# A change to a kernel

A Trainium2 kernel in raw Bass. Each change is traced through the code before it is run; then its result is given, and at the end why.

## The inputs

From the reference program:

~~~python
kernel_name = 'mk_xattn_ffn_d2_seqx_r8_3e7f0e'
~~~

The reference program's inputs, by name, type and shape:

~~~text
x: float32 [16, 128, 256]
ctx_2048: float32 [16, 128, 256]
L0_xattn_ssm_kernel: float32 [16, 256]
L0_xattn_D: float32 [16]
L0_ffn_gate_weight: float32 [16, 256]
L0_ffn_e_score_correction_bias: float32 [16]
L0_ffn_gate_w: float32 [16, 128, 256]
L0_ffn_up_w: float32 [16, 128, 256]
L0_ffn_down_w: float32 [16, 256, 128]
L0_ffn_sh_gate_w: float32 [256, 256]
L0_ffn_sh_up_w: float32 [256, 256]
L0_ffn_sh_down_w: float32 [256, 256]
L1_ffn_Wg: float32 [8, 256]
L1_ffn_W1: float32 [896, 256]
L1_ffn_W2: float32 [256, 896]
L1_ffn_W3: float32 [896, 256]
L1_ffn_A1: float32 [8, 32, 256]
L1_ffn_B1: float32 [8, 896, 32]
L1_ffn_A2: float32 [8, 32, 896]
L1_ffn_B2: float32 [8, 256, 32]
L1_ffn_A3: float32 [8, 32, 256]
L1_ffn_B3: float32 [8, 896, 32]
~~~

## The kernel

This version passes the check below. Parts that the changes do not touch are left out, as marked.

~~~python
import concourse.bass as bass
from concourse import mybir
from contextlib import ExitStack
FP32 = mybir.dt.float32
F32R = mybir.dt.float32r
BF16 = mybir.dt.bfloat16
FP16 = mybir.dt.float16
INT32 = mybir.dt.int32
ALU = mybir.AluOpType
ACT = mybir.ActivationFunctionType
AX = mybir.AxisListType
P = 128
BATCH = 16
SEQ = 128
DIM = 256
TOKENS = BATCH * SEQ
TILES = TOKENS // P
HALVES = DIM // P
EPS = 1e-5
HEADS = 16
HEAD_DIM = 8
CHUNK_B = 8
CHUNKS = BATCH // CHUNK_B
KPAD = 3 * P
KV_SLOTS, CONV_SETS = 3, 2
CONV_ORDER = [(h, c) for c in range(CHUNKS) for h in range(HEADS)]
GROUP_T = 512
TOKEN_GROUPS = TOKENS // GROUP_T
EXPERTS = 16
GROUPS = 4
TOP_GROUPS = 2
TOP_EXPERTS = 4
ROUTED_SCALE = 2.5
SHARED_BLOCKS = 2
FBLOCKS = EXPERTS + SHARED_BLOCKS
MOE_COLS = 3 * DIM
SHARED_STEPS = TOKEN_GROUPS * SHARED_BLOCKS
SHARED_EARLY = 1
# ... lines 39 to 43 left out
ROUTED_PAIRS = (TOKENS * TOP_EXPERTS // P + EXPERTS) // 2
# ... lines 45 to 51 stand in the diff
HOT_TILES = 4
HOT_BLOCKS = TILES // HOT_TILES
# ... lines 54 to 56 left out
CTX_SLOTS = 3
LORA_EXPERTS = 8
RANK = 32
PICKS = 2
# ... lines 61 to 116 left out
def first_phase(nc, memory, a, x_rows, kpad_dram, y_dram, ident, x_sb, bias_sb, norm, w_hi, w_lo, psum, banks):
    stats, meanvar, rstd, minus_half = norm
    PAIRS_T, QUARTERS, Y_PAIRS, X_SLOTS = TILES // 2, 4, 3, 3
    FIRST_HALF, DVE_ROWS = PAIRS_T // CHUNKS, 3
    with ExitStack() as own:
        def sb(name, shape, dt=FP32, **where):
            return own.enter_context(nc.sbuf_tensor(name, shape, dt, **where))
# ... lines 124 to 128 left out
        with nc.sbuf_tensor("kpad", [HEADS, KPAD], FP32) as kpad:
# ... lines 130 to 133 left out
        d_col, warm = sb("d_col", [HEADS, 1]), sb("sigmoid_warm", [P, 1])
    x_hi, x_lo = (memory.enter_context(nc.sbuf_tensor(name, [P, CHUNKS, HALVES, CHUNK_T], F32R))
                  for name in ("moe_x_hi", "moe_x_lo"))
    TOEPLITZ_PARTS = ((0, 2), (2, HEADS // 2), (HEADS // 2, HEADS))
    with ExitStack() as s:
        def sem(name):
            return s.enter_context(nc.semaphore(name))
# ... lines 141 to 148 left out
        hi_split, first_low, lo_split = map(sem, ("hi_split", "first_low", "lo_split"))
        staged = [sem(f"staged{i}") for i in range(STAGES)]
        att_turned, x_added, stats_done, mv_done, rstd_step = map(sem, (
            "att_turned", "x_added", "stats_done", "mv_done", "rstd_step"))
# ... lines 153 to 155 left out
        y_stored = [sem(f"y_stored{i}") for i in range(Y_PAIRS)]
        q_banks = banks[4:8]
        back_banks, turn_bank, logit_bank = [banks[b] for b in (4, 5, 1, 3)], banks[6], banks[7]
        block = s.enter_context(nc.Block())
# ... lines 160 to 521 left out
def pick_first_max(dve_step, nc, values, shape, order, scratch):
    top, hit, top_hit = scratch
    top_wide, top_hit_wide = top.unsqueeze(2).broadcast_to(shape), top_hit.unsqueeze(2).broadcast_to(shape)
    dve_step(nc.vector.reduce_max(top, values, axis=AX.X))
    dve_step(nc.vector.tensor_tensor(hit, values, top_wide, ALU.is_equal))
    dve_step(nc.vector.tensor_tensor(hit, hit, order, ALU.mult))
    dve_step(nc.vector.reduce_max(top_hit, hit, axis=AX.X))
    dve_step(nc.vector.tensor_tensor(hit, hit, top_hit_wide, ALU.is_equal))
    dve_step(nc.vector.scalar_tensor_tensor(values, hit, -BIG, values, ALU.mult, ALU.add))
    return hit
def attention_rstd(nc, norm, tiles, step, n):
    meanvar, rstd, minus_half = norm[1:]
# ... lines 534 to 538 left out
class FirstGroup:
    def __init__(self, sem):
# ... lines 541 to 544 left out
        self.scores_done, self.scores_copied, self.top_done, self.exp_done, self.inverse_done = map(sem, (
            "scores_done", "scores_copied", "top_done", "exp_done", "inverse_done"))
        self.scaled_done, self.att_done, self.x_added, self.stats_done, self.mv_done = map(sem, (
            "scaled_done", "att_done", "x_added", "stats_done", "mv_done"))
        self.rstd_step, self.z_ready, self.turned, self.xt_copied, self.x_hi_done = map(sem, (
# ... lines 550 to 555 stand in the diff
        self.weights = sb("att_weights", [P, TG, HALVES, DIM])
# ... lines 557 to 560 left out
            "att_minus_top", "att_total", "att_inverse"))
# ... lines 562 to 573 stand in the diff
    nc.gpsimd.wait_ge(early.rstd_step, 2 * G + 1)
    nc.gpsimd.tensor_tensor(early.rstd2[:, tiles], early.rstd2[:, tiles], norm[3][:, tiles], ALU.pow)\
      .then_inc(early.rstd_step, 1)
def moe_phase(nc, memory, a, y_dram, slots_dram, ident, x_sb, bias_sb, comb_idx, x_hi, x_lo, w_hi, w_lo, ctx_ring,
              banks, norm, early):
    def sb(name, shape, dt=FP32):
        return memory.enter_context(nc.sbuf_tensor(name, shape, dt))
    T, E, G, PER = TILES, EXPERTS, GROUPS, EXPERTS // GROUPS
# ... lines 582 to 596 stand in the diff
    with ExitStack() as scratch:
        def once(name, shape, dt=FP32):
            return scratch.enter_context(nc.sbuf_tensor(name, shape, dt))
        silu, act = (once(n, [P, 2, GROUP_T]) for n in ("moe_silu", "moe_act"))
# ... lines 601 to 603 left out
        best = once("best", [P, T, 8])
        with ExitStack() as of_groups:
            pair_hi, pair_lo, g_top, g_second, g_score, g_low, g_lost, g_limit, beaten = (
                of_groups.enter_context(nc.sbuf_tensor(n, shape, FP32)) for n, shape in (
# ... lines 608 to 615 stand in the diff
        tile_ends, w_sum = once("tile_ends", [P, 2 * E]), once("w_sum", [P, T])
        picked, slot = once("picked", [P, T, E], BF16), once("slot", [P, T, E])
        slot_best, tile_at = once("slot_best", [P, T, 8]), once("tile_at", [P, T, 8])
        tile_of, lane_of = (once(n, [P, T, 8], FP16) for n in ("tile_of", "lane_of"))
        below, ones = once("below", [P, P], BF16), once("ones", [P, P], BF16)
        lanes, tile_ids = once("lanes", [P, P], FP16), once("tile_ids", [P, ROUTED_TILES], FP16)
        token_ids, expert_ids = once("token_ids", [P, T]), once("expert_ids", [P, E])
# ... lines 623 to 636 stand in the diff
    turn_banks, gu_banks, y_banks, ht_bank, first_bank = banks[0:2], banks[2:4], banks[4:6], banks[6], banks[7]
    w_flat = [w[:, :, :].rearrange("p n c -> p (n c)") for w in (w_hi, w_lo)]
    with ExitStack() as s:
        def sem(name):
            return s.enter_context(nc.semaphore(name))
        order_done, sigmoid_done, step, picked_ready, weights_ready, weights_stored = map(sem, (
            "order_done", "sigmoid_done", "step", "picked_ready", "weights_ready", "weights_stored"))
        gu_done, silu_done, prod_done, hi_done, down_done, out_copied = map(sem, (
            "gu_done", "silu_done", "prod_done", "hi_done", "down_done", "out_copied"))
# ... lines 646 to 654 stand in the diff
        later_lows = sem("later_lows")
        block = s.enter_context(nc.Block())
        def spread(v, block, width):
            return v[:, block * HOT_TILES:(block + 1) * HOT_TILES, 0:TOP_EXPERTS].unsqueeze(3).broadcast_to(
# ... lines 659 to 672 left out
        def _(sp):
            for n in range(SHARED_BLOCKS):
                sp.dma_start(down_w[:, n, :], a["moe_weights"][EXPERTS + n, :, 2 * DIM:3 * DIM]).then_inc(down_loaded, 16)
# ... lines 676 to 681 stand in the diff
            sp.wait_ge(offsets_ready, 1)
            for q in range(ROUTED_PAIRS):
                sp.wait_ge(y_copied, q + 1)
                if q < STAGE_SLOTS:
                    sp.dma_start(lora_stage[:, q, :], lora_unit(a, q)).then_inc(lora_staged, 16)
                if q == STAGE_SLOTS:
                    sp.dma_start(early.gate_sb[:, :, :], a["lora_gate"]).then_inc(early.gate_loaded, 16)
# ... lines 689 to 696 stand in the diff
                sp.wait_ge(early.ctx_loaded[b], 32)
            sp.wait_ge(lora_staged, 16 * STAGE_SLOTS)
            sp.wait_ge(later_lows, 16 * (FBLOCKS - LOWS_EARLY))
        @block.tensor
        def _(pe):
# ... lines 702 to 705 left out
            def shared_down(m):
                n, first, last_one = m % SHARED_BLOCKS, m % 2 == 0, m % 2 == 1
                if m == 0:
                    pe.wait_ge(down_loaded, 16 * SHARED_BLOCKS)
                pe.wait_ge(prod_done, m + 1)
                if first and m >= 2:
                    pe.wait_ge(out_copied, m)
                for t in range(GROUP_T // P):
                    last = nc.tensor.matmul(out_banks[t // 2][:, (t % 2) * DIM:(t % 2 + 1) * DIM],
                                            act[:, m % 2, t * P:(t + 1) * P], down_w[:, n, :],
                                            start=(first and t % 2 == 0), stop=last_one, skip_group_check=True)
                last.then_inc(down_done, 1)
            def slot_ranks():
                pe.wait_ge(order_done, 4)
                pe.wait_ge(picked_ready, 1)
                nc.tensor.matmul(rank_bank[:, 0:T * E], below[:, :], picked[:, :, :], start=True, stop=False,
                                 skip_group_check=True)
# ... lines 723 to 730 left out
            def slot_table(block):
                pe.wait_ge(lane_hit, block + 1)
                for n in range(block * HOT_TILES * TOP_EXPERTS, (block + 1) * HOT_TILES * TOP_EXPERTS):
                    if n % TOP_EXPERTS == 0 and block < HOT_BLOCKS - 1:
                        pe.wait_ge(hot_ready, n // TOP_EXPERTS + 1)
                    elif n % TOP_EXPERTS == 0:
                        pe.wait_ge(last_hot_ready, n // TOP_EXPERTS + 1 - block * HOT_TILES)
# ... lines 738 to 743 stand in the diff
                if m + LAG < SHARED_STEPS:
# ... lines 745 to 755 stand in the diff
                    w_offset[0:1, 2 * q:2 * (q + LOAD_PAIRS)], [mybir.EngineType.PE], min_val=0,
                    max_val=(E - 1) * MOE_COLS,
                    skip_runtime_bounds_check_because="VectorE clamps the expert to 0..E-1 before the offset is made")
                for k in range(LOAD_PAIRS):
                    offset[q + k] = values[2 * k:2 * k + 2]
# ... lines 761 to 832 left out
            def first_logits():
                pe.wait_ge(early.gate_loaded, 16)
                pe.wait_ge(early.xt_copied, 1)
                for k in range(TG):
                    for c in range(HALVES):
                        last = nc.tensor.matmul(first_bank[:, k * LORA_EXPERTS:(k + 1) * LORA_EXPERTS],
# ... lines 839 to 849 stand in the diff
                        load_offsets(n)
                if 3 <= n < ROUTED_PAIRS + 3:
# ... lines 852 to 863 left out
        def _(act_eng):
            def silu_of(m):
                if m >= SHARED_EARLY:
                    act_eng.wait_ge(gu_done, m + 1 - SHARED_EARLY)
                nc.scalar.activation(silu[:, m % 2, :], gate_banks[m % 2][:, :], ACT.Silu).then_inc(silu_done, 1)
            def shared_rows(g):
                act_eng.wait_ge(down_done, SHARED_BLOCKS * (g + 1))
# ... lines 871 to 877 stand in the diff
# ... lines 878 to 884 left out
# ... lines 885 to 895 stand in the diff
                if q >= 2:
                    act_eng.wait_ge(down_done, of_pairs(q - 1))
# ... lines 898 to 905 stand in the diff
                else:
                    act_eng.wait_ge(down_done, SHARED_STEPS)
                nc.scalar.copy(xt_hi[:, q % 2, :], turn_banks[q % 2][:, :]).then_inc(hi_done, 1)
            def y_copy(q):
                act_eng.wait_ge(down_done, of_pairs(q + 1))
# ... lines 911 to 937 left out
            for n in range(STEPS_ROUTED):
# ... lines 939 to 948 left out
                if n == EXP_AT:
# ... lines 950 to 960 stand in the diff
            nc.gpsimd.memset(ones[:, :], 1.0)
            nc.gpsimd.memset(below[:, :], 1.0).then_inc(order_done, 1)
            nc.gpsimd.memset(upto[:, :, :], 1.0).then_inc(order_done, 1)
            pool.wait_ge(order_done, 2)
            nc.gpsimd.affine_select(out=below[:, :], in_=below[:, :], compare_op=ALU.is_gt, fill=0.0,
                                    base=0, pattern=[[1, P]], channel_multiplier=-1)
            pool.wait_ge(order_done, 3)
            nc.gpsimd.affine_select(out=upto[:, :, :], in_=upto[:, :, :], compare_op=ALU.is_ge, fill=0.0,
                                    base=0, pattern=[[1, E], [-1, E]], channel_multiplier=0)
# ... lines 970 to 990 stand in the diff
                nc.gpsimd.indirect_dma_start(
                    out=rows_in[:, i % ROW_SLOTS, :], out_offset=None, in_=y_dram[:, :],
                    in_offset=bass.IndirectOffsetOnAxis(ap=slot_token[:, i:i + 1], axis=0))\
                  .then_inc(gathered[i // 2 % (ROW_SLOTS // 2)], 16)
                if i % 2 == 0:
                    continue
                first = i // 2 - FIRST_GATHERS
# ... lines 998 to 1017 left out
        def _(dve):
            steps = [0]
            def dve_step(ins):
                steps[0] += 1
                ins.then_inc(step, 1)
                dve.wait_ge(step, steps[0])
# ... lines 1024 to 1074 left out
            def shared_product(m):
                dve.wait_ge(silu_done, m + 1)
                if m >= 2:
                    dve.wait_ge(down_done, m - 1)
                nc.vector.tensor_tensor(act[:, m % 2, :], silu[:, m % 2, :], up_banks[m % 2][:, :],
                                        ALU.mult).then_inc(prod_done, 1)
# ... lines 1081 to 1129 left out
            def tile_hots(block):
                nc.vector.tensor_tensor(hot_rows(tile_hot, block), ids(tile_ids, ROUTED_TILES),
                                        spread(tile_of, block, ROUTED_TILES), ALU.is_equal).then_inc(tile_hit, 1)
                if block < HOT_BLOCKS - 1:
                    return
                dve.wait_ge(tile_hit, block + 1)
                for u in range(block * HOT_TILES, (block + 1) * HOT_TILES):
                    rows = slice(u * TOP_EXPERTS, (u + 1) * TOP_EXPERTS)
# ... lines 1138 to 1161 stand in the diff
            shared_product(0)
# ... lines 1163 to 1172 left out
            dve.wait_ge(gu_done, SHARED_STEPS // 2 - SHARED_EARLY)
            lane_hots(0)
            shared_product(4)
            tile_hots(0)
            lane_hots(1)
# ... lines 1178 to 1190 stand in the diff
                    dve.wait_ge(down_done, of_pairs(q - 1))
                nc.vector.tensor_tensor(ht_lo[:, q % 2, :], ht_bank[:, (q % 2) * DIM:(q % 2 + 1) * DIM],
                                        ht_hi[:, q % 2, :].bitcast(FP32), ALU.subtract).then_inc(ht_low, 1)
            def weight_products(q):
                dve.wait_ge(gathered[q % (ROW_SLOTS // 2)], 32 * (2 * q // ROW_SLOTS + 1))
# ... lines 1196 to 1269 left out
            def first_shift():
                logits = first_bank[:, 0:TG * LORA_EXPERTS].rearrange("p (t e) -> p t e", e=LORA_EXPERTS)
                dve.wait_ge(early.logits_done, 1)
                nc.vector.reduce_max(early.prob_sum[:, :], logits, axis=AX.X).then_inc(early.step, 1)
# ... lines 1274 to 1279 stand in the diff
                if n < ROUTED_PAIRS:
# ... lines 1281 to 1299 left out
                if n == INPUT_AT:
# ... lines 1301 to 1307 stand in the diff
    slot = b % CTX_SLOTS
    sp.dma_start(ctx_ring[:, slot, 0:DIM], a["ctx_keys"][b * SEQ:(b + 1) * SEQ, :]).then_inc(loaded, 16)
    sp.dma_start(ctx_ring[:, slot, DIM:].rearrange("p (m t) -> p m t", m=HALVES),
# ... lines 1311 to 1313 left out
TG = 2
GT = TG * P
NG = TILES // TG
# ... lines 1317 to 1323 stand in the diff
W_CHUNK = [LORA_BLOCKS] + list(range(LORA_BLOCKS))
# ... lines 1325 to 1332 left out
def tail_phase(nc, memory, a, stage, slots_dram, out_rows, ident, x_sb, comb_idx, norm, w_hi, w_lo, ctx_ring, banks,
               early):
    stats, meanvar, rstd, minus_half = norm
    def sb(name, shape, dt=FP32):
        return memory.enter_context(nc.sbuf_tensor(name, shape, dt))
    T, E = TILES, LORA_EXPERTS
# ... lines 1339 to 1344 left out
    sb("first_group_place", [P, FIRST_WORDS])
    rows_back, weights, y, scaled, z = early.rows_back, early.weights, early.y, early.scaled, early.z
# ... lines 1347 to 1355 stand in the diff
    t_hi, t_lo = (sb(n, [P, HALVES, GT], F32R) for n in ("t_hi", "t_lo"))
    x_banks, out_banks, term_banks, att_banks = ([banks[b] for b in group] for group in (
        X_BANKS, OUT_BANKS, TERM_BANKS, ATT_BANKS))
    with ExitStack() as s:
        def sem(name):
# ... lines 1361 to 1368 stand in the diff
            early.scores_done, early.top_done, early.exp_done, early.inverse_done, early.scaled_done)
        att_done, x_added, stats_done, mv_done, rstd_step = (
            early.att_done, early.x_added, early.stats_done, early.mv_done, early.rstd_step)
# ... lines 1372 to 1379 stand in the diff
            "first_done", "second_done", "silu_done", "prod_done", "weighted", "both_done", "hi_done", "lo_done",
            "down_done"))
        terms_done = [sem("second_terms_done"), sem("both_terms_done")]
        t_mul, t_sum, t_hi_done, t_lo_done, out_done, out_added = map(sem, (
            "t_mul", "t_sum", "t_hi_done", "t_lo_done", "out_done", "out_added"))
        block = s.enter_context(nc.Block())
# ... lines 1386 to 1415 left out
        def _(pe):
# ... lines 1417 to 1536 left out
            def spread_picks(G):
                if G == 0:
                    pe.wait_ge(ident_cast, 1)
                pe.wait_ge(picks_ready, G + 1)
                for kind in range(PICKS):
                    for half in range(HALVES):
                        for k in range(TG):
                            picked = masks[:, k, kind, half * 4:(half + 1) * 4, :].rearrange("p e r -> p (e r)")
                            cols = slice(half * GT + k * P, half * GT + (k + 1) * P)
                            last = nc.tensor.matmul(att_banks[kind][:, cols], picked, ident_16[:, :], start=True,
                                                    stop=True)
                    last.then_inc(masks_spread, 1)
                if G >= 2:
                    pe.wait_ge(out_added, G - 1)
                for pick in range(PICKS):
                    for k in range(TG):
                        last = nc.tensor.matmul(out_banks[G % 2][:, pick * GT + k * P:pick * GT + (k + 1) * P],
# ... lines 1554 to 1561 stand in the diff
                G = attention_group(S)
                if is_chunk(S) and S >= 1:
                    base(S)
# ... lines 1565 to 1588 left out
        def _(act):
            def high_weights(k):
                if k >= STAGE_SLOTS:
                    act.wait_ge(staged[k % STAGE_SLOTS], 16 * (k // STAGE_SLOTS))
                nc.scalar.copy(w_hi[:, W_CHUNK[k // 2], (k % 2) * W_COLS:(k % 2 + 1) * W_COLS],
                               stage[:, k % STAGE_SLOTS, :]).then_inc(hi_split, 1)
# ... lines 1595 to 1640 left out
            def picks_copies(G):
# ... lines 1642 to 1649 left out
                nc.scalar.copy(rw_sb[:, G % 2, :, :], out_banks[G % 2][:, :].rearrange("p (k t) -> p k t", k=PICKS))\
                  .then_inc(rw_copied, 1)
# ... lines 1652 to 1662 stand in the diff
                if G is not None:
# ... lines 1664 to 1691 left out
        def _(pool):
# ... lines 1693 to 1722 left out
            def terms_sum(g):
                pool.wait_ge(t_mul, 2 * (g + 1))
                nc.gpsimd.tensor_tensor(mix[:, 0, :], mix[:, 0, :], mix[:, 1, :], ALU.add).then_inc(t_sum, 1)
            def x_low_part(G):
# ... lines 1727 to 1734 stand in the diff
                g, n = S // FB, S % FB
# ... lines 1736 to 1756 left out
                if is_chunk(S):
# ... lines 1758 to 1764 stand in the diff
                dve.wait_ge(step, steps[0])
            wide = [P, TG, E]
            def low_weights(k):
                dve.wait_ge(hi_split, k + 1)
# ... lines 1769 to 1829 left out
            def router_shift(G):
                logits = att_banks[0][:, 0:TG * E].rearrange("p (t e) -> p t e", e=E)
                dve.wait_ge(logits_done, G + 1)
                if G >= 1:
                    dve.wait_ge(picks_ready, G)
                dve_step(nc.vector.reduce_max(prob_sum[:, :], logits, axis=AX.X))
                nc.vector.tensor_tensor(probs[:, :, :], logits, prob_sum[:, :].unsqueeze(2).broadcast_to(wide),
# ... lines 1837 to 1865 stand in the diff
                if u == 2:
                    dve.wait_ge(am_lo_pool, 2 * g + 1)
                if u == 3:
                    dve.wait_ge(am_lo_dve, 2 * g + 1)
                dve.wait_ge(masks_copied, PICKS * g + kind + 1)
                a_bank = (att_banks if g else term_banks)[w]
                nc.vector.tensor_tensor(mix[:, w, :], a_bank[:, :], masks_sb[:, g % 2, kind, :], ALU.mult)\
                  .then_inc(am_mul, 1)
# ... lines 1874 to 1898 left out
            def add_out(g):
                tiles = slice(TG * g, TG * g + TG)
                dve.wait_ge(out_done, g + 1)
                nc.vector.tensor_tensor(x_sb[:, tiles, :], x_sb[:, tiles, :],
# ... lines 1903 to 1916 stand in the diff
                of_group = n == 0 and 0 <= g < NG
# ... lines 1918 to 2027 left out
~~~

## The check

Each version is built for the chip and then run in the instruction-level simulator with its race detector on. The run must end, and the outputs must be finite and agree with the reference within bounds. A version can fail by a data race, a semaphore race, a deadlock, NaN or inf, wrong values, a read of memory that it has not written, or a refusal by the build. The simulator fills memory that was never written with NaN and refuses most reads of bytes that still belong to an earlier tile.

## Change 1, to the kernel above

~~~diff
--- before.py
+++ after.py
@@ -45,7 +45,9 @@
 ROUTED_TILES = 2 * ROUTED_PAIRS
 LATE_TILES = ROUTED_TILES - EXPERTS
 FIRST_PAIRS = 12
-SCRATCH_REST = 400
+SCRATCH_REST = 342
+DOWNS_LATE = 2
+EXPERTS_AT = 320
 ROW = DIM + EXPERTS
 ROW_SLOTS, Y_SLOTS = 8, 4
 RANK_STEP = 1
@@ -550,6 +552,8 @@
             "rstd_step", "z_ready", "turned", "xt_copied", "x_hi_done"))
         self.x_low, self.logits_done, self.exp_ready, self.gate_loaded, self.step = map(sem, (
             "x_low", "logits_done", "exp_ready", "gate_loaded", "step"))
+        self.probs_exp, self.order_made = map(sem, ("probs_exp", "order_made"))
+        self.y_stored = [sem(f"y_stored{i}") for i in range(Y_SLOTS)]
     def place(self, sb):
         T = TILES
         self.rows_back = sb("rows_back", [P, ROW_TILES, TOP_EXPERTS * DIM])
@@ -562,12 +566,16 @@
         self.stats2, self.meanvar2, self.rstd2 = sb("stats2", [P, T, 6]), sb("meanvar2", [P, T, 2]), sb("rstd2", [P, T])
         self.gate_sb, self.probs = sb("lora_gate", [P, HALVES, LORA_EXPERTS]), sb("probs", [P, TG, LORA_EXPERTS])
         self.prob_sum = sb("lora_total", [P, TG])
+        self.order, self.hit = sb("lora_order", [P, LORA_EXPERTS]), sb("lora_hit", [P, PICKS, TG, LORA_EXPERTS])
+        self.top, self.top_hit = sb("picked_top", [P, PICKS, TG]), sb("lora_top_hit", [P, TG])
+        self.rw = sb("rw", [P, TG, PICKS])
 FIRST_GATHERS = 19
 ADD_AT, STATS_AT, NORMALIZE_AT, SCORES_AT, COPY_AT, TOP_AT = (
-    {22: 0, 26: 1}, {24: 0, 28: 1}, {27: 0, 31: 1}, {28: 0, 32: 1}, {29: 0, 33: 1}, {29: 0, 33: 1})
-ADD_REST_AT, RSTD_BEHIND = {23: 0, 27: 1}, {28: 0, 32: 1}
+    {22: 0, 26: 1}, {23: 0, 27: 1}, {26: 0, 29: 1}, {27: 0, 30: 1}, {28: 0, 31: 1}, {28: 0, 31: 1})
+ADD_REST_AT, RSTD_BEHIND = {23: 0, 27: 1}, {27: 0, 30: 1}
 EXP_AT, SCALE_AT, OUT_AT, ADD_OUT_AT, INPUT_AT, TURN_INPUT_AT, SPLIT_AT, GATE_AT, SHIFT_AT = (
-    34, 35, 36, 37, 38, 39, 40, 40, 41)
+    32, 33, 34, 35, 36, 37, 38, 38, 39)
+PROBS_AT, PICKS_AT = 41, 41
 def router_rstd(nc, early, norm, G):
     tiles = slice(TG * G, TG * G + TG)
     nc.gpsimd.tensor_scalar_add(early.rstd2[:, tiles], early.meanvar2[:, tiles, 1], EPS).then_inc(early.rstd_step, 1)
@@ -582,15 +590,14 @@
     N_PICKS, h_cols = T * TOP_EXPERTS, 2 * P
     with nc.sbuf_tensor("lane_hot", [P, N_PICKS // 2, P], FP16) as lane_hot:
         pass
-    with nc.sbuf_tensor("reached", [P, LATE_TILES, 2 * E], FP32) as reached:
-        pass
     ht_hi, ht_lo = (sb(n, [P, 2, h_cols], F32R) for n in ("ht_hi", "ht_lo"))
     sl, h = (sb(n, [P, 2, h_cols]) for n in ("routed_silu", "routed_h"))
     y_out = sb("y_out", [P, Y_SLOTS, 2 * DIM])
     with nc.sbuf_tensor("tile_hot", [P, N_PICKS, ROUTED_TILES], FP16) as tile_hot:
         pass
     lora_stage = sb("lora_stage_early", [P, STAGE_SLOTS, W_COLS])
-    is_expert, tile_expert = sb("is_expert", [P, ROUTED_TILES, E], BF16), sb("tile_expert", [P, ROUTED_TILES])
+    is_expert = sb("is_expert", [P, ROUTED_TILES, E], BF16)
+    sb("rest_of_tile_hot", [P, ROUTED_TILES])
     w_offset, slot_token = sb("w_offset", [P, ROUTED_TILES], INT32), sb("slot_token", [P, ROUTED_TILES], INT32)
     row_w, slot_w = sb("row_w", [P, 2, 2, E]), sb("slot_w", [P, 2, 2])
     sb("rest_of_x_lo", [P, 68])
@@ -608,8 +615,9 @@
                     ("pair_hi", [P, T * G, 2]), ("pair_lo", [P, T * G, 2]), ("g_top", [P, T, G]), ("g_second", [P, T, G]),
                     ("g_score", [P, T, G]), ("g_low", [P, T, G]), ("g_lost", [P, T, G]), ("g_limit", [P, T, G]),
                     ("beaten", [P, T, G, G])))
-        per_kind, late_expert, over = (once("per_kind", [P, 2, E, E]), once("late_expert", [P, LATE_TILES]),
-                                       once("over", [P, LATE_TILES]))
+        per_kind, reached = once("per_kind", [P, 2, E, E]), once("reached", [P, 2 * E])
+        expert_at, over, places = (once(n, [P, 1]) for n in ("expert_at", "over", "places"))
+        first_places = once("first_places", [P, 1])
         kinds, kinds_upto, kinds_before = (once(n, [P, 2, E]) for n in ("kinds", "kinds_upto", "kinds_before"))
         ahead, shift_back, later, second_shift, third_shift, tiles_of = (once(n, [P, E]) for n in (
             "ahead", "shift_back", "later", "second_shift", "third_shift", "tiles_of"))
@@ -623,14 +631,15 @@
         thresholds, upto = once("thresholds", [P, T]), once("upto", [P, E, E])
         per_expert = once("per_expert", [P, E, E])
         first_slot, late_base = once("first_slot", [P, E]), once("late_base", [P, E])
-        tile_nums = once("tile_nums", [P, LATE_TILES])
     early.place(sb)
     sb("rest_of_scratch", [P, SCRATCH_REST])
     with nc.sbuf_tensor("lane_hot_late", [P, N_PICKS // 2, P], FP16) as lane_hot_late:
         pass
     rows_in = sb("rows_in", [P, ROW_SLOTS, ROW])
-    with nc.sbuf_tensor("shared_out", [P, 2, GROUP_T // P, DIM], FP32) as shared_out:
+    with nc.sbuf_tensor("shared_out", [P, GROUP_T // P, DIM], FP32) as shared_out_even:
         pass
+    ctx_words = ctx_ring[:, :, :].rearrange("p s c -> p (s c)")
+    shared_outs = shared_out_even[:, :, :], ctx_words[:, 0:GROUP_T // P * DIM].rearrange("p (t d) -> p t d", d=DIM)
     xt_hi, xt_lo = (sb(n, [P, 2, GROUP_T], F32R) for n in ("moe_xt_hi", "moe_xt_lo"))
     gate_banks, up_banks, out_banks = banks[0:2], banks[2:4], banks[4:6]
     rank_bank, table_bank = banks[6], banks[7]
@@ -646,9 +655,9 @@
         x_added, down_loaded = [sem(f"x_added{i}") for i in range(2)], sem("down_loaded")
         ranks_done, tile_hit, hot_ready, last_hot_ready, table_done, offsets_ready, table_ready = map(sem, (
             "ranks_done", "tile_hit", "hot_ready", "last_hot_ready", "table_done", "offsets_ready", "table_ready"))
-        lane_hit = sem("lane_hit")
+        lane_hit, expert_found, experts_spread = map(sem, ("lane_hit", "expert_found", "experts_spread"))
         gathered = [sem(f"gathered{i}") for i in range(ROW_SLOTS // 2)]
-        y_stored = [sem(f"y_stored{i}") for i in range(Y_SLOTS)]
+        y_stored = early.y_stored
         turned, xt_low, w_mul, w_found = map(sem, ("turned", "xt_low", "w_mul", "w_found"))
         h_turned, ht_high, ht_low, y_copied, lora_staged = map(sem, (
             "h_turned", "ht_high", "ht_low", "y_copied", "lora_staged"))
@@ -676,6 +685,7 @@
             sp.wait_ge(weights_ready, 1)
             sp.dma_start(y_dram.rearrange("(t p) d -> p t d", p=P)[:, :, DIM:ROW], weights[:, :, :])\
               .then_inc(weights_stored, 16)
+            sp.wait_ge(x_added[1], 16 * (TOKEN_GROUPS // 2))
             for b in range(CTX_SLOTS):
                 load_ctx(sp, a, ctx_ring, b, early.ctx_loaded[b])
             sp.wait_ge(table_done, HOT_BLOCKS)
@@ -689,8 +699,6 @@
                 sp.dma_start(slots_dram.rearrange("(i p) d -> p i d", p=P)[:, 2 * q:2 * q + 2, :],
                              y_out[:, q % Y_SLOTS, :].rearrange("p (k d) -> p k d", k=2))\
                   .then_inc(y_stored[q % Y_SLOTS], 16)
-            for i in range(Y_SLOTS):
-                sp.wait_ge(y_stored[i], 16 * (ROUTED_PAIRS // Y_SLOTS))
             for i in range(2):
                 sp.wait_ge(x_added[i], 16 * (TOKEN_GROUPS // 2))
             for b in range(CTX_SLOTS):
@@ -738,6 +746,11 @@
                     last = nc.tensor.matmul(table_bank[:, 0:ROUTED_TILES], lane_rows(n), tile_hot[:, n, :],
                                             start=(n == 0), stop=(n == N_PICKS - 1))
                 last.then_inc(table_done, 1)
+            def spread_experts():
+                pe.wait_ge(expert_found, 1)
+                nc.tensor.matmul(rank_bank[:, EXPERTS_AT:EXPERTS_AT + ROUTED_TILES], expert_at[:, :].broadcast_to([P, P]),
+                                 ident[:, 0:ROUTED_TILES], start=True, stop=True, skip_group_check=True)\
+                  .then_inc(experts_spread, 1)
             for m in range(SHARED_EARLY, LAG):
                 shared_gate_up(m)
             for m in range(SHARED_STEPS):
@@ -745,11 +758,13 @@
                     shared_gate_up(m + LAG)
                 if m == RANK_STEP:
                     slot_ranks()
-                if m == SHARED_STEPS - 1:
-                    slot_table(0)
-                shared_down(m)
-            for block in range(1, HOT_BLOCKS):
+                if m < SHARED_STEPS - DOWNS_LATE:
+                    shared_down(m)
+            for block in range(HOT_BLOCKS):
                 slot_table(block)
+            shared_down(SHARED_STEPS - 2)
+            spread_experts()
+            shared_down(SHARED_STEPS - 1)
             offset = {}
             def load_offsets(q):
                 _, values = nc.values_load_multi_w_load_instructions(
@@ -839,11 +854,12 @@
                                                 early.x_t[:, c, k * P:(k + 1) * P], early.gate_sb[:, c, :],
                                                 start=(c == 0), stop=(c == HALVES - 1))
                 last.then_inc(early.logits_done, 1)
-            pe.wait_ge(offsets_ready, 1)
-            load_offsets(0)
             for n in range(STEPS_ROUTED):
                 if n < ROUTED_PAIRS:
                     turn_rows(n)
+                if n == 0:
+                    pe.wait_ge(offsets_ready, 1)
+                    load_offsets(0)
                 if 1 <= n <= ROUTED_PAIRS:
                     gate_up(n - 1)
                     if n % LOAD_PAIRS == 0 and n < ROUTED_PAIRS:
@@ -871,7 +887,7 @@
                 if g >= 2:
                     act_eng.wait_ge(x_added[g % 2], 16 * (g // 2))
                 for o in range(2):
-                    nc.scalar.copy(shared_out[:, g % 2, 2 * o:2 * o + 2, :],
+                    nc.scalar.copy(shared_outs[g % 2][:, 2 * o:2 * o + 2, :],
                                    out_banks[o][:, :].rearrange("p (t d) -> p t d", t=2)).then_inc(out_copied, 1)
             def token_numbers(block):
                 act_eng.wait_ge(tile_hit, block + 1)
@@ -885,11 +901,12 @@
             for m in range(SHARED_STEPS):
                 if m + 1 < SHARED_STEPS:
                     silu_of(m + 1)
-                if m % 2 == 0 and m >= 2:
+                if m in (2, 4):
                     shared_rows(m // 2 - 1)
             act_eng.wait_ge(order_done, 4)
             for block in range(HOT_BLOCKS - 1):
                 token_numbers(block)
+            shared_rows(TOKEN_GROUPS - 2)
             shared_rows(TOKEN_GROUPS - 1)
             def hidden_high(q):
                 act_eng.wait_ge(h_turned, q + 1)
@@ -898,8 +915,7 @@
                 nc.scalar.copy(ht_hi[:, q % 2, :], ht_bank[:, (q % 2) * DIM:(q % 2 + 1) * DIM]).then_inc(ht_high, 1)
             def rows_high(q):
                 if q == 0:
-                    for i in range(2):
-                        act_eng.wait_ge(x_added[i], 16 * (TOKEN_GROUPS // 2))
+                    act_eng.wait_ge(x_added[0], 16 * (TOKEN_GROUPS // 2))
                 act_eng.wait_ge(turned, q + 1)
                 if q >= 2:
                     act_eng.wait_ge(gu_done, of_pairs(q - 1) - SHARED_EARLY)
@@ -950,11 +966,14 @@
                     first_exponentials()
                 if n == SPLIT_AT:
                     first_input_copies()
+                if n == PROBS_AT:
+                    act_eng.wait_ge(early.exp_ready, 1)
+                    nc.scalar.activation(early.probs[:, :, :], early.probs[:, :, :], ACT.Exp).then_inc(early.probs_exp, 1)
         @block.gpsimd
         def _(pool):
             def add_rows(g):
                 pool.wait_ge(out_copied, 2 * (g + 1))
-                nc.gpsimd.dma_start(x_sb[:, 4 * g:4 * g + 4, :], shared_out[:, g % 2, :, :], accum_op=ALU.add)\
+                nc.gpsimd.dma_start(x_sb[:, 4 * g:4 * g + 4, :], shared_outs[g % 2], accum_op=ALU.add)\
                   .then_inc(x_added[g % 2], 16)
             nc.gpsimd.memset(beaten[:, :, :, :], 0.0)
             nc.gpsimd.memset(choice[:, :, E:], 2 * BIG).then_inc(order_done, 1)
@@ -970,21 +989,27 @@
             for out, base, pattern, partition in (
                     (thresholds, 0, [[P, T]], 0), (expert_ids, 0, [[1, E]], 0), (token_ids, 0, [[P, T]], 1),
                     (first_slot, 0, [[P, E]], 0), (late_base, P * (E - 1), [[-P, E]], 0),
-                    (tile_nums, E, [[1, LATE_TILES]], 0), (tile_ids, 0, [[1, ROUTED_TILES]], 0),
+                    (places, 0, [[0, 1]], 1), (first_places, 0, [[0, 1]], 1), (tile_ids, 0, [[1, ROUTED_TILES]], 0),
                     (lanes, 1, [[1, P]], 0)):
                 last = nc.gpsimd.iota(out[:, :], pattern=pattern, base=base, channel_multiplier=partition,
                                       allow_small_or_imprecise_dtypes=True)
             last.then_inc(order_done, 1)
+            pool.wait_ge(order_done, 4)
+            nc.gpsimd.affine_select(out=first_places[:, :], in_=first_places[:, :], compare_op=ALU.is_gt, fill=0.0,
+                                    base=E, pattern=[[0, 1]], channel_multiplier=-1).then_inc(order_done, 1)
             for k in range(LOWS_EARLY, FBLOCKS):
                 nc.gpsimd.dma_start(w_lo[:, W_ORDER[k], :], a["moe_weights"][W_ORDER[k]], accum_op=ALU.add)\
                   .then_inc(later_lows, 16)
             for m in range(SHARED_STEPS):
                 if m % 2 == 0 and m >= 2:
                     add_rows(m // 2 - 1)
-            add_rows(TOKEN_GROUPS - 1)
             pool.wait_ge(table_ready, 1)
             pool.wait_ge(weights_stored, 16)
             for i in range(ROUTED_TILES):
+                if i == ROW_SLOTS:
+                    add_rows(TOKEN_GROUPS - 1)
+                    nc.gpsimd.iota(early.order[:, :], pattern=[[-1, LORA_EXPERTS]], base=LORA_EXPERTS,
+                                   channel_multiplier=0, allow_small_or_imprecise_dtypes=True).then_inc(early.order_made, 1)
                 if i >= ROW_SLOTS:
                     pool.wait_ge(turned, (i - ROW_SLOTS) // 2 + 1)
                     pool.wait_ge(w_mul, (i - ROW_SLOTS) // 2 + 1)
@@ -1138,24 +1163,27 @@
                     nc.vector.tensor_scalar_mul(tile_hot[:, rows, :], tile_hot[:, rows, :], token_ids[:, u:u + 1])\
                       .then_inc(last_hot_ready, 1)
             def tile_experts():
-                late, by_tile = [P, LATE_TILES, 2 * E], [P, ROUTED_TILES, E]
                 dve.wait_ge(table_done, HOT_BLOCKS)
                 nc.vector.tensor_copy(slot_token[:, :], table_bank[:, 0:ROUTED_TILES]).then_inc(table_ready, 1)
+                dve.wait_ge(order_done, 5)
                 nc.vector.tensor_scalar_add(tile_ends[:, 0:E], kinds_upto[:, 0, :], float(E))
                 dve_step(nc.vector.tensor_scalar(tile_ends[:, E:2 * E], kinds_upto[:, 1, :], kinds_upto[:, 0, E - 1:E],
                                                  float(E), ALU.add, ALU.add))
-                nc.vector.tensor_copy(tile_expert[:, 0:E], expert_ids[:, :])
-                dve_step(nc.vector.tensor_tensor(reached[:, :, :], tile_nums[:, :].unsqueeze(2).broadcast_to(late),
-                                                 tile_ends[:, :].unsqueeze(1).broadcast_to(late), ALU.is_ge))
-                dve_step(nc.vector.reduce_sum(late_expert[:, :], reached[:, :, :], axis=AX.X))
-                dve_step(nc.vector.tensor_scalar(over[:, :], late_expert[:, :], E - 0.5, -float(E), ALU.is_gt, ALU.mult))
-                dve_step(nc.vector.tensor_tensor(late_expert[:, :], late_expert[:, :], over[:, :], ALU.add))
-                dve_step(nc.vector.tensor_scalar_min(tile_expert[:, E:], late_expert[:, :], float(E - 1)))
-                nc.vector.tensor_scalar_mul(w_offset[:, :], tile_expert[:, :], float(MOE_COLS))\
-                  .then_inc(offsets_ready, 1)
+                dve_step(nc.vector.tensor_scalar(reached[:, :], tile_ends[:, :], places[:, 0:1], None, ALU.is_le))
+                dve_step(nc.vector.reduce_sum(expert_at[:, :], reached[:, :], axis=AX.X))
+                dve_step(nc.vector.tensor_scalar(over[:, :], expert_at[:, :], E - 0.5, -float(E), ALU.is_gt, ALU.mult))
+                dve_step(nc.vector.tensor_tensor(expert_at[:, :], expert_at[:, :], over[:, :], ALU.add))
+                dve_step(nc.vector.tensor_scalar_min(expert_at[:, :], expert_at[:, :], float(E - 1)))
+                nc.vector.tensor_tensor(expert_at[:, :], expert_at[:, :], first_places[:, :], ALU.add)\
+                  .then_inc(expert_found, 1)
+            def expert_tables():
+                by_tile = [P, ROUTED_TILES, E]
+                tile_expert = rank_bank[:, EXPERTS_AT:EXPERTS_AT + ROUTED_TILES]
+                dve.wait_ge(experts_spread, 1)
+                nc.vector.tensor_scalar_mul(w_offset[:, :], tile_expert, float(MOE_COLS)).then_inc(offsets_ready, 1)
                 nc.vector.tensor_scalar_add(comb_idx[:, :, :], slot_best[:, :, 0:TOP_EXPERTS], -1.0)
                 dve_step(nc.vector.tensor_tensor(
-                    is_expert[:, :, :], tile_expert[:, :].unsqueeze(2).broadcast_to(by_tile),
+                    is_expert[:, :, :], tile_expert.unsqueeze(2).broadcast_to(by_tile),
                     expert_ids[:, :].unsqueeze(1).broadcast_to(by_tile), ALU.is_equal))
             group_scores()
             dve.wait_ge(order_done, 1)
@@ -1178,13 +1206,14 @@
             shared_product(5)
             tile_hots(1)
             lane_hots(2)
-            shared_product(6)
             tile_hots(2)
             lane_hots(3)
+            dve.wait_ge(gu_done, SHARED_STEPS - 2 - SHARED_EARLY)
+            tile_hots(3)
+            shared_product(6)
+            tile_experts()
             shared_product(7)
-            dve.wait_ge(gu_done, SHARED_STEPS - SHARED_EARLY)
-            tile_hots(3)
-            tile_experts()
+            expert_tables()
             def hidden_low(q):
                 dve.wait_ge(ht_high, q + 1)
                 if q >= 2:
@@ -1274,6 +1303,16 @@
                 dve.wait_ge(early.step, 1)
                 nc.vector.tensor_tensor(early.probs[:, :, :], logits, early.prob_sum[:, :].unsqueeze(2).broadcast_to(
                     [P, TG, LORA_EXPERTS]), ALU.subtract).then_inc(early.exp_ready, 1)
+            early_steps = [1]
+            def early_step(ins):
+                early_steps[0] += 1
+                ins.then_inc(early.step, 1)
+                dve.wait_ge(early.step, early_steps[0])
+            def first_picks():
+                dve.wait_ge(early.probs_exp, 1)
+                lora_probs(nc, early, early_step)
+                dve.wait_ge(early.order_made, 1)
+                lora_picks(nc, early, early_step)
             for n in range(STEPS_ROUTED):
                 if 3 <= n < ROUTED_PAIRS + 3:
                     hidden_low(n - 3)
@@ -1301,7 +1340,23 @@
                     first_input()
                 if n == SHIFT_AT:
                     first_shift()
+                if n == PICKS_AT:
+                    first_picks()
     return lora_stage
+def lora_probs(nc, early, step):
+    probs, prob_sum = early.probs[:, :, :], early.prob_sum[:, :]
+    step(nc.vector.reduce_sum(prob_sum, probs, axis=AX.X))
+    step(nc.vector.reciprocal(prob_sum, prob_sum))
+    step(nc.vector.tensor_tensor(probs, probs, prob_sum.unsqueeze(2).broadcast_to([P, TG, LORA_EXPERTS]), ALU.mult))
+def lora_picks(nc, early, step):
+    wide, prob_sum, top = [P, TG, LORA_EXPERTS], early.prob_sum[:, :], early.top
+    for k in range(PICKS):
+        pick_first_max(step, nc, early.probs[:, :, :], wide, early.order[:, :].unsqueeze(1).broadcast_to(wide),
+                       (top[:, k, :], early.hit[:, k, :, :], early.top_hit[:, :]))
+    step(nc.vector.tensor_tensor(prob_sum, top[:, 0, :], top[:, 1, :], ALU.add))
+    step(nc.vector.reciprocal(prob_sum, prob_sum))
+    step(nc.vector.tensor_tensor(early.rw[:, :, :].rearrange("p t k -> p k t"), top[:, :, :],
+                                 prob_sum.unsqueeze(1).broadcast_to([P, PICKS, TG]), ALU.mult))
 def lora_unit(a, k):
     return a["lora_weights"][W_CHUNK[k // 2], :, (k % 2) * W_COLS:(k % 2 + 1) * W_COLS]
 def load_ctx(sp, a, ctx_ring, b, loaded):
@@ -1317,7 +1372,7 @@
 FB = LORA_BLOCKS
 LAST_CHUNK = NG * FB
 END_STEP = LAST_CHUNK + 4
-FIRST_WORDS = 24576 // 4 + 3 * TILES * HALVES + 9 * TILES + 2 * 2 * LORA_EXPERTS + TG
+FIRST_WORDS = 24576 // 4 + 3 * TILES * HALVES + 9 * TILES + (1 + 2 * TG) * 2 * LORA_EXPERTS + 2 * TG + 2 * TG * PICKS
 ROW_TILES = 2
 STAGE_SLOTS, W_COLS = 4, LORA_COLS // 2
 W_UNITS = 2 * LORA_CHUNKS
@@ -1347,9 +1402,8 @@
     minus_top, total, inverse, x_t = early.minus_top, early.total, early.inverse, early.x_t
     stats2, meanvar2, rstd2 = early.stats2, early.meanvar2, early.rstd2
     gate_sb, probs, prob_sum = early.gate_sb, early.probs, early.prob_sum
-    order, hit, warm = sb("lora_order", [P, E]), sb("lora_hit", [P, TG, E]), sb("exp_warm", [P, 1])
-    top, top_hit = sb("picked_top", [P, PICKS, TG]), sb("lora_top_hit", [P, TG])
-    masks, rw = sb("picked_masks", [P, TG, PICKS, E, RANK], BF16), sb("rw", [P, TG, PICKS])
+    hit, rw = early.hit, early.rw
+    masks = sb("picked_masks", [P, TG, PICKS, E, RANK], BF16)
     ident_16 = sb("ident_16", [P, P], BF16)
     rw_sb = sb("rw_sb", [P, 2, PICKS, GT])
     hid_hi, hid_lo = (sb(n, [P, 2, 2, GT], F32R) for n in ("hid_hi", "hid_lo"))
@@ -1361,8 +1415,8 @@
             return s.enter_context(nc.semaphore(name))
         ctx_loaded, gathered, step = early.ctx_loaded, early.gathered, early.step
         staged = [sem(f"lora_staged{i}") for i in range(STAGE_SLOTS)]
-        hi_split, lo_split, order_done, ident_cast, stored = map(sem, (
-            "lora_hi_split", "lora_lo_split", "order_done", "ident_cast", "stored"))
+        hi_split, lo_split, ident_cast, stored = map(sem, (
+            "lora_hi_split", "lora_lo_split", "ident_cast", "stored"))
         added, att_stats, att_mv, att_rstd, y_ready = (
             early.added, early.att_stats, early.att_mv, early.att_rstd, early.y_ready)
         scores_done, top_done, exp_done, inverse_done, scaled_done = (
@@ -1372,8 +1426,9 @@
         z_ready, turned, xt_copied, x_hi_done, x_low = (
             early.z_ready, early.turned, early.xt_copied, early.x_hi_done, early.x_low)
         logits_done, exp_ready = early.logits_done, early.exp_ready
-        probs_exp, picks_ready, masks_spread, rw_spread, masks_copied, rw_copied = map(
-            sem, ("probs_exp", "picks_ready", "masks_spread", "rw_spread", "masks_copied", "rw_copied"))
+        probs_exp = early.probs_exp
+        picks_ready, masks_spread, rw_spread, masks_copied, rw_copied = map(
+            sem, ("picks_ready", "masks_spread", "rw_spread", "masks_copied", "rw_copied"))
         a_done, am_mul, am_hi_done, am_lo_dve, am_lo_pool = map(sem, (
             "a_done", "am_mul", "am_hi_done", "am_lo_dve", "am_lo_pool"))
         first_done, second_done, silu_done, prod_done, weighted, both_done, hi_done, lo_done, down_done = map(sem, (
@@ -1554,8 +1609,8 @@
                                                 rw[:, k, pick:pick + 1].broadcast_to([P, P]), ident[:, :], start=True,
                                                 stop=True)
                 last.then_inc(rw_spread, 1)
+            spread_picks(0)
             low_rank_in(0)
-            spread_picks(0)
             base(0)
             for S in range(END_STEP):
                 g, n = S // FB, S % FB
@@ -1652,11 +1707,11 @@
             def picks_exp(G):
                 act.wait_ge(exp_ready, G + 1)
                 nc.scalar.activation(probs[:, :, :], probs[:, :, :], ACT.Exp).then_inc(probs_exp, 1)
-            nc.scalar.activation(warm[:, :], minus_half[:, 0:1], ACT.Exp)
-            picks_exp(0)
-            for k in range(STAGE_SLOTS):
-                high_weights(k)
+            high_weights(0)
+            high_weights(1)
             picks_copies(0)
+            high_weights(2)
+            high_weights(3)
             for S in range(END_STEP):
                 g, n = S // FB, S % FB
                 G = attention_group(S)
@@ -1727,8 +1782,8 @@
                 pool.wait_ge(x_hi_done, G + 1)
                 nc.gpsimd.tensor_tensor(x_lo[G % 2][:, :, :], x_t[:, :, :], x_hi[G % 2][:, :, :].bitcast(FP32),
                                         ALU.subtract).then_inc(x_low, 1)
-            nc.gpsimd.iota(order[:, :], pattern=[[-1, E]], base=E, channel_multiplier=0,
-                           allow_small_or_imprecise_dtypes=True).then_inc(order_done, 1)
+            for k in range(Y_SLOTS):
+                pool.wait_ge(early.y_stored[k], 16 * (ROUTED_PAIRS // Y_SLOTS))
             for t in range(TG, 2 * TG):
                 gather(t, range(TOP_EXPERTS))
             for S in range(END_STEP):
@@ -1758,7 +1813,7 @@
                     weight(S, 0)
         @block.vector
         def _(dve):
-            steps = [1]
+            steps = [1 + 18]
             def dve_step(ins):
                 steps[0] += 1
                 ins.then_inc(step, 1)
@@ -1837,29 +1892,14 @@
                                         ALU.subtract).then_inc(exp_ready, 1)
             def router_probs(G):
                 dve.wait_ge(probs_exp, G + 1)
-                dve_step(nc.vector.reduce_sum(prob_sum[:, :], probs[:, :, :], axis=AX.X))
-                dve_step(nc.vector.reciprocal(prob_sum[:, :], prob_sum[:, :]))
-                dve_step(nc.vector.tensor_tensor(probs[:, :, :], probs[:, :, :],
-                                                 prob_sum[:, :].unsqueeze(2).broadcast_to(wide), ALU.mult))
+                lora_probs(nc, early, dve_step)
             def router_picks(G):
-                if G == 0:
-                    dve.wait_ge(order_done, 1)
-                else:
+                if G >= 1:
                     dve.wait_ge(rw_spread, G)
-                hit_wide = hit[:, :, :].unsqueeze(3).broadcast_to([P, TG, E, RANK])
-                for k in range(PICKS):
-                    pick_first_max(dve_step, nc, probs[:, :, :], wide, order[:, :].unsqueeze(1).broadcast_to(wide),
-                                   (top[:, k, :], hit[:, :, :], top_hit[:, :]))
-                    if k == 0:
-                        dve_step(nc.vector.tensor_copy(masks[:, :, 0, :, :], hit_wide))
-                    else:
-                        dve_step(nc.vector.tensor_tensor(masks[:, :, 1, :, :], hit_wide, masks[:, :, 0, :, :],
-                                                         ALU.subtract))
-                dve_step(nc.vector.tensor_tensor(prob_sum[:, :], top[:, 0, :], top[:, 1, :], ALU.add))
-                dve_step(nc.vector.reciprocal(prob_sum[:, :], prob_sum[:, :]))
-                nc.vector.tensor_tensor(rw[:, :, :].rearrange("p t k -> p k t"), top[:, :, :],
-                                        prob_sum[:, :].unsqueeze(1).broadcast_to([P, PICKS, TG]), ALU.mult)\
-                  .then_inc(picks_ready, 1)
+                    lora_picks(nc, early, dve_step)
+                first, second = (hit[:, k, :, :].unsqueeze(3).broadcast_to([P, TG, E, RANK]) for k in range(PICKS))
+                nc.vector.tensor_copy(masks[:, :, 0, :, :], first)
+                nc.vector.tensor_tensor(masks[:, :, 1, :, :], second, first, ALU.subtract).then_inc(picks_ready, 1)
             def inputs_product(g, u):
                 kind, w = u // 2, u % 2
                 dve.wait_ge(a_done, 2 * g + w + 1)
@@ -1903,14 +1943,15 @@
                                         out_banks[g % 2][:, :].rearrange("p (t d) -> p t d", t=TG), ALU.add)\
                   .then_inc(out_added, 1)
             nc.vector.tensor_copy(ident_16[:, :], ident[:, :]).then_inc(ident_cast, 1)
+            router_picks(0)
             low_weights(0)
             low_weights(1)
-            router_probs(0)
-            router_picks(0)
+            for k in range(Y_SLOTS):
+                dve.wait_ge(early.y_stored[k], 16 * (ROUTED_PAIRS // Y_SLOTS))
+            inputs_product(0, 0)
+            inputs_product(0, 1)
             low_weights(2)
             low_weights(3)
-            inputs_product(0, 0)
-            inputs_product(0, 1)
             for S in range(END_STEP):
                 g, n = S // FB, S % FB
                 G = attention_group(S)
~~~

### Trace

1. Hunks in order.
- Constants: SCRATCH_REST 342, DOWNS_LATE 2, EXPERTS_AT 320.
- FirstGroup: gains probs_exp, order_made, y_stored; place() gains order, hit, top, top_hit, rw; step tables move.
- Scratch: reached, expert_at, over, places, first_places replace the late tensors; tile_expert becomes filler.
- shared_out: even half before xt_hi, odd half in ctx_ring.
- Semaphores: expert_found, experts_spread.
- SP: new x_added[1] wait, y_stored waits dropped.
- PE: spread_experts, downs 6 and 7 late, offset wait after turn_rows(0).
- ACT: shared_rows order, x_added wait, Exp at step 41.
- Pool: places, affine_select, add_rows(3) and an iota at i == 8.
- DVE: tile_experts split, tile_hots earlier, first_picks.
- Tail: picks of group 0 moved out, FIRST_WORDS, y_stored waits, new opening orders.

2. Does the PE/DVE/ACT order close into a cycle? PE runs downs 0..5, slot_table 0..3, down 6, spread, down 7. slot_table(3) needs `last_hot_ready` from tile_hots(3), which DVE issues after `wait_ge(gu_done, 5)`; gate_up(5) precedes on PE. slot_table blocks 0..2 need ACT token_numbers, which ACT reaches after silu_of(7) and shared_rows(1), needing down_done 4. shared_product(6) needs silu_done 7 and down_done 5. Down 6 needs prod_done 7 and out_copied 6, from shared_rows(2) after token_numbers, tile_hit 3. tile_experts needs table_done 4, before down 6. Spread needs expert_found, then product 7 (down_done 6), then down 7. Acyclic.

3. tile_hots(3) formerly waited for gu_done 7; does it write bytes still read by gate_up 6 or 7? ht_hi, ht_lo, sl, h take 8192 bytes, y_out 8192, so tile_hot starts 16384 into the region, 10240 bytes long. If the region starts at x_hi (16384 bytes), tile_hot covers x_lo chunk 0 (8192 bytes) and the first 2048 bytes of chunk 1, half 0: exactly tokens of group 2, steps 4 and 5. gu_done 5 plus the one early step covers steps 0..5. Blocks 0..2 end at 7680, inside chunk 0. Consistent. slot_token and w_offset may lie in group 3's part, but both follow table_done, and matmuls complete in program order by the Trainium skill's TensorE page.

4. Expert arithmetic. places[p] = p; reached = (tile_ends <= p); tile_ends are at least 16, so p < 16 counts 0 and first_places adds p. For p >= 16 the count, minus 16 where above 15.5, capped at 15, repeats the old rule; first_places there is 0 through `base=E`, is_gt. The matmul gives column j the value expert_at[j]. Operands are fp32 in SBUF. order_done reaches 5 after affine_select and DVE waits 5. Correct values.

5. rank_bank columns 320..399 end at byte 1600 of 2048. `start=True` clears bits, not data, by the skill's PSUM page. ht_bank is the same bank: can PE write it while DVE still reads tile_expert? The hidden transposes need h, which DVE forms after the stepped is_equal in expert_tables. Closed as far as the printed order goes.

6. turn_rows(0) before the offset wait writes banks[0], last read by silu_of(6); down 7 already waited prod_done 8, so silu is finished.

7. shared_out. The even half is 4096 bytes, as is xt_hi, and rows_high(0) waits x_added[0] = 32, covering add_rows(0) and (2). xt_lo no longer aliases it. The odd half in ctx_ring is last read by add_rows(3); SP waits x_added[1] = 32 before load_ctx. Pool reaches add_rows(3) after eight gathers, needing table_ready and weights_stored, both earlier. No cycle.

8. The iota into early.order at i == 8 may run over old scratch. What lies there? order sits near byte 25696 of the early area, and scratch tensors near that end are per_expert, first_slot, late_base. expert_ids, still read by expert_tables, lies over 2 KiB earlier by the allocation order. Lines 601 to 603 are hidden, so this is an estimate; the ranks use per_expert before table_done.

9. Step counts. early_steps starts at 1; lora_probs adds 3, two picks of 6 add 12, the end adds 3: 18, total 19. Tail starts at `1 + 18`. probs_exp is 1 from the routed phase, and group 1 waits 2. order_made precedes the picks. PICKS_AT 41 is a step the earlier SHIFT_AT 41 already reached.

10. FIRST_WORDS grows by 96 - 4 ... recomputed: old 32 + 2 = 34, new 80 + 4 + 8 = 92, growth 58, equal to the cut in SCRATCH_REST. New tensors: 8 + 32 + 4 + 2 + 4 = 50 words, so 8 words spare. Could padding break it? If each tensor were rounded to 32 bytes, order 8, hit 32, top, top_hit, rw 8 each, and prob_sum 8, the group would take 104 words against 92 (96 rounded), and rw would begin where masks begins. No printed line fixes the rounding of raw allocations; without it the place covers everything. This stays the open risk.

11. y_stored. 40 pairs over 4 slots give 160 each. DVE waits before mix and Pool before gather; the four semaphores outlive the phase through FirstGroup. ACT's copies and the masks write run before any such wait; masks lies past first_group_place, away from y_out at 8192..16384. The places of masks_sb and the other hidden tail tensors are not printed.

12. Tail order. masks use hit[0] and hit[1] separately, second minus first, as before. spread_picks(0) needs picks_ready 1 and ident_cast, both first on DVE. inputs_product(0, 0) before low_weights(2) needs a_done; low_rank_in uses chunk LORA_BLOCKS, units 0 and 1, already split. Acyclic.

13. Stage tables: STATS_AT 23 equals ADD_REST_AT 23, and the waits behind these stages are partly hidden; semaphores named added and att_stats exist for them.

14. Weighing: the counts, waits and arithmetic agree. The riskiest new access is tile_hots(3) over x_lo, closed by `dve.wait_ge(gu_done, SHARED_STEPS - 2 - SHARED_EARLY)`. Remaining doubt lies in allocation rounding and y_out's reuse. A pass is forecast.

Verdict before the run: it passes the check (chance of passing: 66 in 100).

### Result

The version failed with a data race.

~~~text
RaceCondition: Single-core race (core 0)
WRITE(g_lost) without proper synchronization with prior op WRITE(places) which is Pool instruction #131, but this WRITE is only synchronized with Pool instructions through #120.
Prior Instruction I-5349 :  PL Iota out=[dt.float32@places_set:[[1, 128], [1, 1]]] pattern=[[0, 1]] base=0 channel_multiplier=1 
Current Instruction I-5832 : DVE TensorReduce wait:S[step]>=6 out=[dt.float32@g_lost_set:[[64, 128], [1, 64]]] in=[dt.float32@beaten_set:[[256, 128], [4, 64], [1, 4]]] op=AluOpType.add axis=AxisListType.X  update:S[step]++1
~~~

## Trying a fix

The message sets the DVE write of `g_lost` in the group scores against the earlier Pool iota into `places`, instruction #131, while DVE is synchronized with Pool only through #120. `of_groups` ends before `per_kind` is allocated, so both lists start on the same bytes. In words per partition `g_lost` covers 512..575; `per_kind` takes 512 and `reached` 32, so `places` begins at about 546 and `first_places` follows inside the same range. DVE waits only for `order_done` 1 before the scores, but the iotas come later on Pool, so the scores could also destroy the values. The change put both there; the removed `tile_nums` stood at the scratch end. A repair can take bytes outside `of_groups`. A longer wait on DVE would leave the scores overwriting both values. The other Pool constants already lie beyond word 896, where `beaten` ends.

~~~diff
--- before.py
+++ after.py
@@ -617,6 +617,5 @@
                     ("beaten", [P, T, G, G])))
         per_kind, reached = once("per_kind", [P, 2, E, E]), once("reached", [P, 2 * E])
-        expert_at, over, places = (once(n, [P, 1]) for n in ("expert_at", "over", "places"))
-        first_places = once("first_places", [P, 1])
+        expert_at, over = (once(n, [P, 1]) for n in ("expert_at", "over"))
         kinds, kinds_upto, kinds_before = (once(n, [P, 2, E]) for n in ("kinds", "kinds_upto", "kinds_before"))
         ahead, shift_back, later, second_shift, third_shift, tiles_of = (once(n, [P, E]) for n in (
@@ -632,4 +631,5 @@
         per_expert = once("per_expert", [P, E, E])
         first_slot, late_base = once("first_slot", [P, E]), once("late_base", [P, E])
+        places, first_places = once("places", [P, 1]), once("first_places", [P, 1])
     early.place(sb)
     sb("rest_of_scratch", [P, SCRATCH_REST])
~~~

Both Pool constants move to the end of scratch, where `tile_nums` stood, more than a thousand words beyond `beaten`. Their number and size are unchanged, and the change freed more scratch than it added, so the space total holds. `early.order` may lie near them, but its iota follows their last use. The race ended the run early, so later risks remain hidden: the moved stage tables, the late `y_stored` waits and the left-out tail tensors. Chance of passing: 66 in 100.

The patched version read memory that it had not written, or went out of bounds.

~~~text
RuntimeError: Attempt to read data for sbuf tensor rw (id: 119) accessed memory that's potentially conflicting with
  - picked_masks (line 1392, 
~~~

### A second try, on top of the first

The `places` race is gone, and the run now reaches a second fault that it hid. The message, cut after `picked_masks`, says that a read of `rw` meets bytes conflicting with that tensor: the open risk of step 10. Likely each allocation is rounded to 8 words; the tail's `masks` then starts at 96 words of the group (92 rounded), counted from `gate_sb`. `gate_sb` and `probs` take 32, `prob_sum` 8, `order` 8, `hit` 32, `top` and `top_hit` 8 each: 96, so `rw` starts exactly there. The change set it off by moving these small tensors into `place()`. A repair can save one rounding. A larger `FIRST_WORDS` would push every following tail tensor up; keeping `top_hit` as a third row of `picked_top` (6 words) puts `rw` at 88..91, inside 92.

~~~diff
--- before.py
+++ after.py
@@ -568,5 +568,5 @@
         self.prob_sum = sb("lora_total", [P, TG])
         self.order, self.hit = sb("lora_order", [P, LORA_EXPERTS]), sb("lora_hit", [P, PICKS, TG, LORA_EXPERTS])
-        self.top, self.top_hit = sb("picked_top", [P, PICKS, TG]), sb("lora_top_hit", [P, TG])
+        self.top = sb("picked_top", [P, PICKS + 1, TG])
         self.rw = sb("rw", [P, TG, PICKS])
 FIRST_GATHERS = 19
@@ -1353,8 +1353,8 @@
     for k in range(PICKS):
         pick_first_max(step, nc, early.probs[:, :, :], wide, early.order[:, :].unsqueeze(1).broadcast_to(wide),
-                       (top[:, k, :], early.hit[:, k, :, :], early.top_hit[:, :]))
+                       (top[:, k, :], early.hit[:, k, :, :], top[:, PICKS, :]))
     step(nc.vector.tensor_tensor(prob_sum, top[:, 0, :], top[:, 1, :], ALU.add))
     step(nc.vector.reciprocal(prob_sum, prob_sum))
-    step(nc.vector.tensor_tensor(early.rw[:, :, :].rearrange("p t k -> p k t"), top[:, :, :],
+    step(nc.vector.tensor_tensor(early.rw[:, :, :].rearrange("p t k -> p k t"), top[:, 0:PICKS, :],
                                  prob_sum.unsqueeze(1).broadcast_to([P, PICKS, TG]), ALU.mult))
 def lora_unit(a, k):
~~~

With one small tensor fewer, `rw` ends at word 92 of the group, so `first_group_place` covers it and `masks` keeps its place. In the routed phase the group and `SCRATCH_REST` together take 440 rounded words, as before the change. The third row of `top` is written and read only by DVE under stepped waits. The remaining risk is a fault further into the tail, in its `y_stored` waits or left-out tensors. Chance of passing: 77 in 100.

The patched version passed the check.

The passing run confirms both repairs together. Neither hunk of the second try was tested alone, and the patched version was not run on a chip. Both faults are cured at their bytes without an added wait, and no part of the change is given up. The second cause rests on 8-word rounding and on left-out tensors in front of `gate_sb`. With that rounding `places` started at word 560 in change 1, not at about 546 as the first try put it; both lie inside `g_lost`. `FIRST_WORDS` now stands 8 words above the unrounded sum, but the tensors from `gate_sb` on, each padded, take all of the 96 words to which their 92 are rounded. The formula still does not pad each tensor, so it is a further place to mend.

## Why change 1 failed

Where two tensors share bytes because a scope was closed, every use of those bytes through one must be done before the first write to them through the other, across engines too. `tile_nums` had protected these lines by standing last in the scratch; `late_expert` and `over` were reused bytes, but written only by DVE.

The second rule: a placeholder must cover every tensor that stays live under it, with each allocation's padding counted.

A chip would be exposed to both: the Trainium skill's overview calls unsynced access to one memory a real hazard, and the write of `masks` would destroy pick weights in `rw` before `spread_picks(0)` reads them.

The trace in hindsight. Step 4 went wrong. It checked "places[p] = p; reached = (tile_ends <= p)" as arithmetic and assumed that the bytes stay private from the iota to the read. It never asked which earlier tensor held them, though the printed `with ExitStack() as of_groups` block ends just before `per_kind` and the sizes add up by hand.

Step 8 asked the aliasing question for `early.order` only, and its byte 25696 rests on a sum with unprinted terms.

Step 10 had the second fault in its hands: its padded count, 104 words against 92 (96 rounded), and its place for `rw` agree with the second message and with the pass of the patched version. It then let "No printed line fixes the rounding" stand as a reason to go on, where its own padded count overran the place and called for the padded case to be made safe. Its 8 spare words hold only for the unrounded sizes. Step 14's riskiest access was neither of the two that failed.

To carry over. When a change adds a small scratch tensor written early by another engine, add up its byte offset against the scope that was closed just before its allocation, and check that the early write comes after the last use of that scope's tensors on those bytes. When tensors move under a placeholder, count each one padded before trusting the placeholder's size.
